# Second MLP contraction with stacked high and low weight halves, later splitting of the first hidden items, and an early Gelu table load

A Trainium2 kernel in raw Bass, reviewed for correctness before it was run.

## The reference

~~~python
import numpy as np
import jax
import jax.numpy as jnp
def _softmax(x, axis=-1):
    return jax.nn.softmax(x, axis=axis)
def _gelu(x):
    return jax.nn.gelu(x, approximate=True)
def _silu(x):
    return jax.nn.silu(x)
def _sigmoid(x):
    return jax.nn.sigmoid(x)
def _layernorm(x, axis=-1, eps=1e-5):
    m = jnp.mean(x, axis=axis, keepdims=True)
    v = jnp.var(x, axis=axis, keepdims=True)
    return (x - m) / jnp.sqrt(v + eps)
def _scatter_add(tgt, idx, src, axis=0):
    return tgt.at[idx].add(src)
def _segment_sum(src, seg, n):
    return jax.ops.segment_sum(src, seg, n)
kernel_name = 'mk_conv_seq_d1_conv_nchw192_0fdf91'
def setup_inputs(seed: int = 0):
    np.random.seed(seed)
    _w = jnp.asarray
    def _rec_inputs():
        import jax
        import jax.numpy as jnp
        _gk = jax.random.key(seed)
        x = 7.572e-06 + 1 * jax.random.normal(jax.random.fold_in(_gk, 1), (16, 192, 56, 56), jnp.float32)
        return x
    x = _rec_inputs()
    def _L0_conv_setup():
        import jax, jax.numpy as jnp
        import numpy as np
        DIM = 192
        HEADS = 6
        HD = DIM // HEADS
        WS = 7
        N = WS * WS
        SHIFT = 3
        HID = 768
        EPS = 1e-05
        SCALE = HD ** (-0.5)
        def _rel_pos_index():
            coords = np.stack(np.meshgrid(np.arange(WS), np.arange(WS), indexing='ij'))
            cf = coords.reshape(2, -1)
            rc = (cf[:, :, None] - cf[:, None, :]).transpose(1, 2, 0)
            rc[:, :, 0] += WS - 1
            rc[:, :, 1] += WS - 1
            rc[:, :, 0] *= 2 * WS - 1
            return rc.sum(-1)
        REL_IDX = jnp.asarray(_rel_pos_index().reshape(-1))
        def _attn_mask(H, W):
            img = np.zeros((H, W))
            sl = (slice(0, -WS), slice(-WS, -SHIFT), slice(-SHIFT, None))
            cnt = 0
            for hs in sl:
                for ws_ in sl:
                    img[hs, ws_] = cnt
                    cnt += 1
            m = img.reshape(H // WS, WS, W // WS, WS).transpose(0, 2, 1, 3).reshape(-1, N)
            diff = m[:, None, :] - m[:, :, None]
            return jnp.asarray(np.where(diff != 0, -100.0, 0.0).astype(np.float32))
        def _ln(x, g, b):
            mu = x.mean(-1, keepdims=True)
            var = ((x - mu) ** 2).mean(-1, keepdims=True)
            return (x - mu) * jax.lax.rsqrt(var + EPS) * g + b
        key = jax.random.key(seed)
        ks = jax.random.split(key, 8)
        s = 0.02
        return {'x': jax.random.normal(ks[0], (16, DIM, 56, 56), jnp.float32), 'qkv_w': jax.random.normal(ks[1], (3 * DIM, DIM), jnp.float32) * s, 'qkv_b': jnp.zeros((3 * DIM,), jnp.float32), 'proj_w': jax.random.normal(ks[2], (DIM, DIM), jnp.float32) * s, 'proj_b': jnp.zeros((DIM,), jnp.float32), 'rpb_table': jax.random.normal(ks[3], ((2 * WS - 1) ** 2, HEADS), jnp.float32) * s, 'norm1_g': jnp.ones((DIM,), jnp.float32), 'norm1_b': jnp.zeros((DIM,), jnp.float32), 'norm2_g': jnp.ones((DIM,), jnp.float32), 'norm2_b': jnp.zeros((DIM,), jnp.float32), 'fc1_w': jax.random.normal(ks[4], (HID, DIM), jnp.float32) * s, 'fc1_b': jnp.zeros((HID,), jnp.float32), 'fc2_w': jax.random.normal(ks[5], (DIM, HID), jnp.float32) * s, 'fc2_b': jnp.zeros((DIM,), jnp.float32)}
    _L0_conv_all = _L0_conv_setup()
    _L0_conv_in = {k: v for k, v in _L0_conv_all.items() if k in ('qkv_w', 'qkv_b', 'proj_w', 'proj_b', 'rpb_table', 'norm1_g', 'norm1_b', 'norm2_g', 'norm2_b', 'fc1_w', 'fc1_b', 'fc2_w', 'fc2_b', )}
    del _L0_conv_all
    return {
        "x": x,
        "L0_conv_qkv_w": _L0_conv_in["qkv_w"],
        "L0_conv_qkv_b": _L0_conv_in["qkv_b"],
        "L0_conv_proj_w": _L0_conv_in["proj_w"],
        "L0_conv_proj_b": _L0_conv_in["proj_b"],
        "L0_conv_rpb_table": _L0_conv_in["rpb_table"],
        "L0_conv_norm1_g": _L0_conv_in["norm1_g"],
        "L0_conv_norm1_b": _L0_conv_in["norm1_b"],
        "L0_conv_norm2_g": _L0_conv_in["norm2_g"],
        "L0_conv_norm2_b": _L0_conv_in["norm2_b"],
        "L0_conv_fc1_w": _L0_conv_in["fc1_w"],
        "L0_conv_fc1_b": _L0_conv_in["fc1_b"],
        "L0_conv_fc2_w": _L0_conv_in["fc2_w"],
        "L0_conv_fc2_b": _L0_conv_in["fc2_b"],
    }
def reference(x, L0_conv_qkv_w, L0_conv_qkv_b, L0_conv_proj_w, L0_conv_proj_b, L0_conv_rpb_table, L0_conv_norm1_g, L0_conv_norm1_b, L0_conv_norm2_g, L0_conv_norm2_b, L0_conv_fc1_w, L0_conv_fc1_b, L0_conv_fc2_w, L0_conv_fc2_b):
    import jax
    import jax.numpy as jnp
    def _L0_conv_ref(x, qkv_w, qkv_b, proj_w, proj_b, rpb_table, norm1_g, norm1_b, norm2_g, norm2_b, fc1_w, fc1_b, fc2_w, fc2_b):
        import jax, jax.numpy as jnp
        import numpy as np
        DIM = 192
        HEADS = 6
        HD = DIM // HEADS
        WS = 7
        N = WS * WS
        SHIFT = 3
        HID = 768
        EPS = 1e-05
        SCALE = HD ** (-0.5)
        def _rel_pos_index():
            coords = np.stack(np.meshgrid(np.arange(WS), np.arange(WS), indexing='ij'))
            cf = coords.reshape(2, -1)
            rc = (cf[:, :, None] - cf[:, None, :]).transpose(1, 2, 0)
            rc[:, :, 0] += WS - 1
            rc[:, :, 1] += WS - 1
            rc[:, :, 0] *= 2 * WS - 1
            return rc.sum(-1)
        REL_IDX = jnp.asarray(_rel_pos_index().reshape(-1))
        def _attn_mask(H, W):
            img = np.zeros((H, W))
            sl = (slice(0, -WS), slice(-WS, -SHIFT), slice(-SHIFT, None))
            cnt = 0
            for hs in sl:
                for ws_ in sl:
                    img[hs, ws_] = cnt
                    cnt += 1
            m = img.reshape(H // WS, WS, W // WS, WS).transpose(0, 2, 1, 3).reshape(-1, N)
            diff = m[:, None, :] - m[:, :, None]
            return jnp.asarray(np.where(diff != 0, -100.0, 0.0).astype(np.float32))
        def _ln(x, g, b):
            mu = x.mean(-1, keepdims=True)
            var = ((x - mu) ** 2).mean(-1, keepdims=True)
            return (x - mu) * jax.lax.rsqrt(var + EPS) * g + b
        B, C, H, W = x.shape
        nW = H // WS * (W // WS)
        x = jnp.transpose(x, (0, 2, 3, 1))
        shortcut = x
        xn = _ln(x, norm1_g, norm1_b)
        xs = jnp.roll(xn, (-SHIFT, -SHIFT), axis=(1, 2))
        xw = xs.reshape(B, H // WS, WS, W // WS, WS, C).transpose(0, 1, 3, 2, 4, 5).reshape(-1, N, C)
        qkv = (xw @ qkv_w.T + qkv_b).reshape(-1, N, 3, HEADS, HD)
        q, k, v = (qkv[:, :, 0], qkv[:, :, 1], qkv[:, :, 2])
        attn = jnp.einsum('bnhd,bmhd->bhnm', q * SCALE, k)
        rpb = rpb_table[REL_IDX].reshape(N, N, HEADS).transpose(2, 0, 1)
        attn = attn + rpb[None]
        mask = _attn_mask(H, W)
        attn = attn.reshape(B, nW, HEADS, N, N) + mask[None, :, None]
        attn = jax.nn.softmax(attn.reshape(-1, HEADS, N, N), axis=-1)
        out = jnp.einsum('bhnm,bmhd->bnhd', attn, v).reshape(-1, N, C)
        out = out @ proj_w.T + proj_b
        out = out.reshape(B, H // WS, W // WS, WS, WS, C).transpose(0, 1, 3, 2, 4, 5).reshape(B, H, W, C)
        out = jnp.roll(out, (SHIFT, SHIFT), axis=(1, 2))
        x = shortcut + out
        h = _ln(x, norm2_g, norm2_b)
        h = jax.nn.gelu(h @ fc1_w.T + fc1_b, approximate=False)
        h = h @ fc2_w.T + fc2_b
        x = x + h
        return jnp.transpose(x, (0, 3, 1, 2))
    def _gn(v, G=32, eps=1e-5):
        B_, C_, H_, W_ = v.shape
        g = v.reshape(B_, G, C_ // G, H_, W_)
        m = jnp.mean(g, axis=(2, 3, 4), keepdims=True)
        s = jnp.var(g, axis=(2, 3, 4), keepdims=True)
        return ((g - m) / jnp.sqrt(s + eps)).reshape(v.shape)
    def _ln_c(v, eps=1e-6):
        m = jnp.mean(v, axis=1, keepdims=True)
        s = jnp.var(v, axis=1, keepdims=True)
        return (v - m) / jnp.sqrt(s + eps)
    def _ln_t(v, eps=1e-5):
        m = jnp.mean(v, axis=-1, keepdims=True)
        s = jnp.var(v, axis=-1, keepdims=True)
        return (v - m) / jnp.sqrt(s + eps)
    def _to_tokens(v):
        B_, C_, H_, W_ = v.shape
        return v.reshape(B_, C_, H_ * W_).transpose(0, 2, 1)
    def _from_tokens(t, like):
        B_, C_, H_, W_ = like.shape
        return t.transpose(0, 2, 1).reshape(B_, C_, H_, W_)
    x = _L0_conv_ref(x, L0_conv_qkv_w, L0_conv_qkv_b, L0_conv_proj_w, L0_conv_proj_b, L0_conv_rpb_table, L0_conv_norm1_g, L0_conv_norm1_b, L0_conv_norm2_g, L0_conv_norm2_b, L0_conv_fc1_w, L0_conv_fc1_b, L0_conv_fc2_w, L0_conv_fc2_b)
    return x
_drawn_inputs = setup_inputs
def setup_inputs(seed=0):
    import zlib
    import numpy as np
    out = dict(_drawn_inputs(seed))
    spreads = {'L0_conv_qkv_b': (0.0, 0.333),
     'L0_conv_proj_b': (0.0, 0.1),
     'L0_conv_norm1_g': (1.0, 0.6),
     'L0_conv_norm1_b': (0.0, 0.8),
     'L0_conv_norm2_g': (1.0, 0.6),
     'L0_conv_norm2_b': (0.0, 0.8),
     'L0_conv_fc1_b': (0.0, 0.1),
     'L0_conv_fc2_b': (0.0, 0.1)}
    factors = {'L0_conv_qkv_w': 3.784, 'L0_conv_rpb_table': 26.72}
    for name, (base, spread) in spreads.items():
        noise = np.random.default_rng([zlib.crc32(name.encode()), seed]).standard_normal(out[name].shape)
        drawn = base * np.exp(spread * noise) if base else spread * noise
        out[name] = jnp.asarray(drawn.astype(out[name].dtype))
    for name, factor in factors.items():
        out[name] = (out[name] * factor).astype(out[name].dtype)
    return out
~~~

## The kernel before

This version passed the check below.

Parts that the change does not touch are left out, as marked.

~~~python
import concourse.bass as bass
from concourse import mybir
from contextlib import ExitStack
B, C, H, W = 16, 192, 56, 56
WS, SHIFT, HEADS, HID = 7, 3, 6, 768
EPS = 1e-5
HD = C // HEADS
N = WS * WS
NP = 64
NW = W // WS
NPAIR = NW // 2
T = WS * W
ROWS = H // WS
STRIPS = B * ROWS
PLAIN = B * (ROWS - 1)
CA, CB = 128, 64
PH = HEADS // 2
XG = T // 4
HT = HID // 128
QKV_SCALE, W_SCALE = 16.0, 64.0
SETUP_LOADS = 16 * 25
WIDE = 512
CUT = W - SHIFT
def swin_block(nc, x, w_qk, w_v, w_proj, w_fc1, w_fc2, b_qk, b_v, b_proj, b_fc1, b_fc2,
               g1, beta1, g2, beta2, rpb, mask, ident, out):
    f32, f16 = mybir.dt.float32, mybir.dt.float16
    ALU, ACT, AX = mybir.AluOpType, mybir.ActivationFunctionType, mybir.AxisListType
    ctx = ExitStack()
    with ctx:
        def sb(name, shape, dt=f32):
            return ctx.enter_context(nc.sbuf_tensor(name, shape, dt))
        def sem(name):
            return ctx.enter_context(nc.semaphore(name))
        ident_sb = sb("ident_sb", [128, 128])
        eps_sb = sb("eps_sb", [128, 4])
        power_sb = sb("power_sb", [128, 4])
        minus_sb = sb("minus_sb", [128, 4])
        g1_sb, beta1_sb = sb("g1_sb", [128, 2]), sb("beta1_sb", [128, 2])
        g2_sb, beta2_sb = sb("g2_sb", [128, 2]), sb("beta2_sb", [128, 2])
        stage_a = sb("stage_a", [128, 3 * C + HID + C])
        stage_b = sb("stage_b", [128, 3 * C + HID + C])
        stage_2 = sb("stage_2", [128, HT * C])
        NWT = 3 * C + HID + C
        OQK, OV, OF1, OPJ = 0, 2 * C, 3 * C, 3 * C + HID
        wa_hi, wa_lo = sb("wa_hi", [128, NWT], f16), sb("wa_lo", [128, NWT], f16)
        wb_hi, wb_lo = sb("wb_hi", [128, NWT], f16), sb("wb_lo", [128, NWT], f16)
        w2_hi, w2_lo = sb("w2_hi", [128, HT * C], f16), sb("w2_lo", [128, HT * C], f16)
        bias_in = sb("bias_in", [128, 5 + HT])
        bias = sb("bias", [128, 5 + HT])
        b_proj_sb = sb("b_proj_sb", [128, 2])
        b_fc2_sb = sb("b_fc2_sb", [128, 2])
        rpb_sb = sb("rpb_sb", [128, PH * N])
        mask_sb = sb("mask_sb", [128, 2, T])
        score_bias = sb("score_bias", [128, 2, PH, T])
        xa = [sb(f"xa{i}", [CA, T]) for i in range(2)]
        xb = [sb(f"xb{i}", [CB, T]) for i in range(2)]
        xw_a, xw_b = sb("xw_a", [CA, NW, NP]), sb("xw_b", [CB, NW, NP])
        stats1, mv1 = sb("stats1", [128, NPAIR, 6]), sb("mv1", [128, NPAIR, 2])
        var1, rstd1, shift1 = sb("var1", [128, 4]), sb("rstd1", [128, 4]), sb("shift1", [128, 4])
        xn_tok = sb("xn_tok", [128, NPAIR, C])
        xna_hi, xna_lo = sb("xna_hi", [CA, NW, NP], f16), sb("xna_lo", [CA, NW, NP], f16)
        xn3 = sb("xn3", [128, NW, NP], f16)
        q_hi, q_lo = sb("q_hi", [128, T], f16), sb("q_lo", [128, T], f16)
        k_hi, k_lo = sb("k_hi", [128, T], f16), sb("k_lo", [128, T], f16)
        q45_hi, q45_lo = sb("q45_hi", [64, T], f16), sb("q45_lo", [64, T], f16)
        k45_hi, k45_lo = sb("k45_hi", [64, T], f16), sb("k45_lo", [64, T], f16)
        v_hi, v_lo = sb("v_hi_sb", [128, NPAIR, C], f16), sb("v_lo_sb", [128, NPAIR, C], f16)
        logits = sb("logits", [128, PH, T])
        expd = sb("expd", [128, PH * NW, N])
        row_max, row_sum = sb("row_max", [128, PH * NW]), sb("row_sum", [128, PH * NW])
        row_inv = sb("row_inv", [128, PH * NW])
        probs = sb("probs", [128, PH, NW, NP])
        pt_hi_sb = sb("pt_hi_sb", [128, NPAIR, PH, 128], f16)
        pt_lo_sb = sb("pt_lo_sb", [128, NPAIR, PH, 128], f16)
        oa_hi, oa_lo = sb("oa_hi", [128, T], f16), sb("oa_lo", [128, T], f16)
        o3 = sb("o3", [128, T], f16)
        pj_a, pj_b = sb("pj_a", [CA, T]), sb("pj_b", [CB, T])
        x1_a = [sb(f"x1_a{i}", [CA, T]) for i in range(2)]
        x1_b = [sb(f"x1_b{i}", [CB, T]) for i in range(2)]
        stats2, mv2 = sb("stats2", [128, 4, 6]), sb("mv2", [128, 4, 2])
        var2, rstd2, shift2 = sb("var2", [128, 4]), sb("rstd2", [128, 4]), sb("shift2", [128, 4])
        x2_tok = sb("x2_tok", [XG, 4, C])
        x2a_hi, x2a_lo = sb("x2a_hi", [CA, T], f16), sb("x2a_lo", [CA, T], f16)
        x23 = sb("x23", [128, T], f16)
        gelu = sb("gelu", [128, 3, T])
        h_hi, h_lo = sb("h_hi", [128, HT, T], f16), sb("h_lo", [128, HT, T], f16)
        f2_a, f2_b = sb("f2_a", [CA, T]), sb("f2_b", [CB, T])
        out_a, out_b = sb("out_a", [CA, T]), sb("out_b", [CB, T])
        ps_s = ctx.enter_context(nc.psum_tensor("ps_s", [128, PH, WIDE], f32))
        ps_o = ctx.enter_context(nc.psum_tensor("ps_o", [128, 2, WIDE], f32))
        ps_w = ctx.enter_context(nc.psum_tensor("ps_w", [128, 3, WIDE], f32))
        weights_in = sem("weights_in")
        bias_full = sem("bias_full")
        weights_ready = sem("weights_ready")
        dve_chain = sem("dve_chain")
        consts_ready = sem("consts_ready")
        x_loaded = [sem("x_loaded0"), sem("x_loaded1")]
        xw_ready = sem("xw_ready")
        xt_full = sem("xt_full")
        aggr1 = sem("aggr1")
# ... lines 101 to 122 left out
        pj_full = sem("pj_full")
        pj_out = sem("pj_out")
        x1_ready = sem("x1_ready")
        x1t_full = sem("x1t_full")
        stat2_chain = sem("stat2_chain")
        aggr2 = sem("aggr2")
        rstd2_ready = sem("rstd2_ready")
        norm2 = sem("norm2")
        n2_full = sem("n2_full")
        x2_hi, x2_lo = sem("x2_hi"), sem("x2_lo")
        f1_full = sem("f1_full")
        gelu_done = sem("gelu_done")
        hh_done = sem("hh_done")
        h_ready = sem("h_ready")
        f2_full = sem("f2_full")
        f2_sum = sem("f2_sum")
        out_ready = sem("out_ready")
        out_stored = sem("out_stored")
        passed_pe, passed_dve = sem("passed_pe"), sem("passed_dve")
        def wait(eng, semaphore, value):
            if not isinstance(value, int) or value > 0:
                eng.wait_ge(semaphore, value)
        def alone(eng, marks):
            eng.sem_inc(marks, 1)
        KINDS = [("pt", 0, NPAIR, 1, (pt_hi, pt_lo), NPAIR), ("f1", 3, 2, 2, (gelu_done,), HT),
                 ("nt", 0, 2, 0, (xn_hi, xn_lo), 2), ("f1", 5, 1, 2, (gelu_done,), HT),
                 ("pj", 0, 2, 1, (pj_out,), 2), ("qk", 0, 3, 0, (qk_hi, qk_lo), 3),
                 ("v", 0, 2, 0, (v_hi_done, v_lo_done), 2), ("f2", 0, 2, 2, (f2_sum,), 2)]
        JOBS = [(k, first + i, lag, done, per) for k, first, n, lag, done, per in KINDS
                for i in range(n)]
        PLACE = {(k, i): p for p, (k, i, *_) in enumerate(JOBS)}
        assert len(JOBS) % 3 == 0
        def bank(kind, i):
            if kind == "f1" and i < 3:
                return ps_s[:, i, :]
            if kind == "n2":
                return ps_o[:, i, :]
            return ps_w[:, PLACE[kind, i] % 3, :]
        def wait_bank(eng, kind, i, t, stages):
# ... lines 162 to 164 left out
            for p, ago in before:
# ... lines 166 to 168 left out
                for semaphore in done:
                    wait(eng, semaphore, (t - ago - lag) * per + j + 1)
                return
        block = ctx.enter_context(nc.Block())
        def dram_rows(tensor, b, c0, c1, row, rows):
            return tensor[bass.ds(b, 1), c0:c1, row * W:(row + rows) * W].rearrange("b c n -> (b c) n")
        def strip_parts(i):
            return [(WS * i + SHIFT, 4, 0), ((WS * i + SHIFT + 4) % H, 3, 4 * W)]
        @block.sync
        def _(sp):
            def load(b, i, slot):
                for row, rows, at in strip_parts(i):
                    sp.dma_start(xa[slot][:, at:at + rows * W],
                                 dram_rows(x, b, 0, CA, row, rows)).then_inc(x_loaded[slot], 16)
                    sp.dma_start(xb[slot][:, at:at + rows * W],
                                 dram_rows(x, b, CA, C, row, rows)).then_inc(x_loaded[slot], 16)
            def store(b, i):
                for row, rows, at in strip_parts(i):
                    sp.dma_start(dram_rows(out, b, 0, CA, row, rows),
                                 out_a[:, at:at + rows * W]).then_inc(out_stored, 16)
                    sp.dma_start(dram_rows(out, b, CA, C, row, rows),
                                 out_b[:, at:at + rows * W]).then_inc(out_stored, 16)
            def step(s, this, later, slot):
                if later is not None:
                    sp.wait_ge(x1_ready, s + 2)
                    load(*later, slot)
                sp.wait_ge(out_ready, s + 1)
                store(*this)
            load(0, 0, 0)
# ... lines 198 to 223 left out
        def _(pe):
            def five(dst, lhs_rhs):
                for n, (lhs, rhs) in enumerate(lhs_rhs):
                    last = nc.tensor.matmul(dst, lhs, rhs, start=n == 0, stop=n == 4)
                return last
            def weights_moving(dst, a_hi, a_lo, three, col, n):
                cols = slice(col, col + n)
                return five(dst, [(a_hi, wa_hi[:, cols]), (a_hi, wa_lo[:, cols]),
                                  (a_lo, wa_hi[:, cols]), (three, wb_hi[:, cols]),
                                  (three, wb_lo[:, cols])])
            def weights_still(dst, a_hi, a_lo, three, col, n):
                cols = slice(col, col + n)
                return five(dst, [(wa_hi[:, cols], a_hi), (wa_hi[:, cols], a_lo),
# ... lines 237 to 247 left out
            last.then_inc(bias_full, 1)
            pe.wait_ge(weights_ready, 1)
            def to_tokens_1(t):
                pe.wait_ge(xw_ready, t + 1)
                wait(pe, s_biased, t)
                wait(pe, gelu_done, HT * (t - 2) + 2)
                for g in range(NPAIR):
                    dst = ps_s[:, g // 2, (g % 2) * C:(g % 2 + 1) * C]
# ... lines 256 to 287 left out
            def scores(t):
                pe.wait_ge(qk_hi, 3 * t + 3)
                pe.wait_ge(qk_lo, 3 * t + 3)
                wait(pe, gelu_done, HT * (t - 2) + 3)
                for w in range(NW):
                    win = slice(w * N, w * N + N)
# ... lines 294 to 333 left out
            def project(u, stages):
                pe.wait_ge(o_hi, 2 * u + 2)
                pe.wait_ge(o_lo, 2 * u + 2)
                for i, m in ((0, CA), (1, CB)):
                    wait_bank(pe, "pj", i, u + 1, stages)
                    weights_still(bank("pj", i)[0:m, 0:T], oa_hi[:, :], oa_lo[:, :], o3[:, :],
                                  OPJ + CA * i, m).then_inc(pj_full, 1)
            def to_tokens_2(u, slot):
                pe.wait_ge(x1_ready, u + 1)
                for g in range(4):
# ... lines 344 to 364 left out
                for j in range(3):
                    hidden_item(j)
            def hidden_item(j):
                weights_still(bank("f1", j)[:, 0:T], x2a_hi[:, :], x2a_lo[:, :], x23[:, :],
                              OF1 + 128 * j, 128).then_inc(f1_full, 1)
            def hidden_rest(m, items, stages):
                for j in items:
                    wait_bank(pe, "f1", j, m + 2, stages)
                    hidden_item(j)
            def contract(m, items, stages):
                if 0 in items:
                    for i in range(2):
                        wait_bank(pe, "f2", i, m + 2, stages)
                for j in items:
                    pe.wait_ge(h_ready, HT * m + j + 1)
                    for i, rows in ((0, CA), (1, CB)):
                        cols = slice(C * j + CA * i, C * j + CA * i + rows)
                        for n, (w2, hh) in enumerate(((w2_hi, h_hi), (w2_hi, h_lo), (w2_lo, h_hi))):
                            last = nc.tensor.matmul(bank("f2", i)[0:rows, 0:T], w2[:, cols],
                                                    hh[:, j, :], start=j == 0 and n == 0,
                                                    stop=j == HT - 1 and n == 2)
                        if j == HT - 1:
                            last.then_inc(f2_full, 1)
            def iteration(t, slot, stages=(0, 1, 2)):
                front, back, mlp = (n in stages for n in range(3))
                u, m = t - 1, t - 2
                if front:
                    to_tokens_1(t)
                if back:
                    turn_probs(u, stages)
                if mlp:
                    hidden_rest(m, (3, 4), stages)
                if back:
                    attend(u)
                if front:
                    to_channels_1(t, stages)
                if mlp:
                    hidden_rest(m, (5,), stages)
                if back:
                    project(u, stages)
                if front:
                    queries_keys(t, stages)
                    values(t, stages)
                if back:
                    to_tokens_2(u, 1 - slot)
                if front:
# ... lines 411 to 429 left out
        def _(act):
            ID = ACT.Identity
# ... lines 432 to 434 left out
            act.dma_start(stage_a[:, OPJ:NWT], w_proj[0:CA, :]).then_inc(weights_in, 16)
            for half in range(2):
                rows = slice(CB * half, CB * half + CB)
                act.dma_start(stage_b[rows, OQK:OV], w_qk[CA:C, :]).then_inc(weights_in, 16)
                act.dma_start(stage_b[rows, OV:OF1], w_v[CA:C, :]).then_inc(weights_in, 16)
                act.dma_start(stage_b[rows, OF1:OPJ], w_fc1[CA:C, :]).then_inc(weights_in, 16)
                act.dma_start(stage_b[rows, OPJ:NWT], w_proj[CA:C, :]).then_inc(weights_in, 16)
            act.dma_start(stage_2[:, :], w_fc2).then_inc(weights_in, 16)
            for dst, src in ((g1_sb, g1), (beta1_sb, beta1), (g2_sb, g2), (beta2_sb, beta2),
                             (b_proj_sb, b_proj), (b_fc2_sb, b_fc2), (rpb_sb, rpb),
                             (ident_sb, ident)):
                act.dma_start(dst[:, :], src).then_inc(weights_in, 16)
            act.dma_start(mask_sb[:, :, :], mask).then_inc(weights_in, 16)
            act.dma_start(bias_in[:, 0:3], b_qk).then_inc(weights_in, 16)
            act.dma_start(bias_in[:, 3:5], b_v).then_inc(weights_in, 16)
            act.dma_start(bias_in[:, 5:5 + HT], b_fc1).then_inc(weights_in, 16)
            act.wait_ge(weights_ready, 1)
            def normalise_1(t):
                act.wait_ge(rstd1_ready, t + 1)
                for g in range(NPAIR):
                    act.activation(xn_tok[:, g, :], ps_s[:, g // 2, (g % 2) * C:(g % 2 + 1) * C], ID,
                                   bias=shift1[:, g:g + 1], scale=rstd1[:, g:g + 1]).then_inc(norm1, 1)
            def probs_hi(u):
                for g in range(NPAIR):
                    act.wait_ge(pt_full, 4 * u + g + 1)
                    act.copy(pt_hi_sb[:, g, :, :], bank("pt", g)[:, 0:PH * 128]
                             .rearrange("p (a n) -> p a n", a=PH)).then_inc(pt_hi, 1)
            def attended_hi(u):
                act.wait_ge(o_full, u + 1)
                act.activation(oa_hi[:, :].rearrange("p (b n) -> p b n", b=2), ps_o[:, :, 0:T // 2], ID,
                               bias=bias[:, 3:4]).then_inc(o_hi, 1)
                act.activation(o3[0:CB, :].rearrange("p (b n) -> p b n", b=2),
                               ps_o[0:CB, :, T // 2:T], ID, bias=bias[0:CB, 4:5]).then_inc(o_hi, 1)
            def normed_hi_1(t):
                for i, m, dst in ((0, CA, xna_hi), (1, CB, xn3)):
                    act.wait_ge(nt_full, 2 * t + i + 1)
                    act.copy(dst[0:m, :, :], bank("nt", i)[0:m, :].rearrange("p (w n) -> p w n", w=NW)
                             ).then_inc(xn_hi, 1)
            def projected(u):
                for i, m, dst in ((0, CA, pj_a), (1, CB, pj_b)):
                    act.wait_ge(pj_full, 2 * u + i + 1)
                    wait(act, x1_ready, u)
                    rolled = dst[:, :].rearrange("p (r w b c) -> p b w r c", r=WS, b=2, c=WS)
                    src = bank("pj", i)[0:m, 0:T].rearrange("p (b w r c) -> p b w r c", b=2,
# ... lines 479 to 504 left out
            def normed_hi_2(u):
                for i, m, dst in ((0, CA, x2a_hi), (1, CB, x23)):
                    act.wait_ge(n2_full, 2 * u + i + 1)
                    act.copy(dst[0:m, :], bank("n2", i)[0:m, 0:T]).then_inc(x2_hi, 1)
            def activate(s, items):
                for j in items:
                    act.wait_ge(f1_full, HT * s + j + 1)
                    wait(act, h_ready, HT * s + j - 2)
                    act.activation(gelu[:, j % 3, :], bank("f1", j)[:, 0:T], ACT.Gelu,
                                   bias=bias[:, 5 + j:6 + j], scale=1.0 / W_SCALE
                                   ).then_inc(gelu_done, 1)
            def exponent(t):
                act.wait_ge(s_shifted, t + 1)
                wait(act, p_ready, t)
                act.activation(expd[:, :, :].rearrange("p a n -> p (a n)"),
                               logits[:, :, :].rearrange("p a n -> p (a n)"), ACT.Exp
                               ).then_inc(p_exp, 1)
            def iteration(t, stages=(0, 1, 2)):
# ... lines 523 to 528 left out
                if mlp:
                    activate(m, (3, 4))
                if back:
                    attended_hi(u)
                if front:
                    normed_hi_1(t)
                if mlp:
                    activate(m, (5,))
                if back:
                    projected(u)
                if front:
                    queries_keys_hi(t)
                    values_hi(t)
                if back:
                    normalise_2(u)
                if front:
                    exponent(t)
                if back:
                    normed_hi_2(u)
                    activate(u, (0, 1, 2))
            iteration(0, (0,))
            iteration(1, (0, 1))
            iteration(2)
            iteration(3)
            with act.Fori(4, STRIPS) as t:
                iteration(t)
            iteration(STRIPS, (1, 2))
            iteration(STRIPS + 1, (2,))
        @block.vector
        def _(dve):
            links = [0]
            def link(instruction):
                links[0] += 1
                instruction.then_inc(dve_chain, 1)
                dve.wait_ge(dve_chain, links[0])
# ... lines 564 to 567 left out
            for kind in range(2):
                for p in range(PH):
                    dve.tensor_tensor(
                        score_bias[:, kind, p, :].rearrange("p (w n) -> p w n", n=N),
                        mask_sb[:, kind, :].rearrange("p (w n) -> p w n", n=N),
                        rpb_sb[:, N * p:N * p + N].unsqueeze(1).to_broadcast([128, NW, N]), ALU.add)
            dve.wait_ge(bias_full, 1)
            for rows, lo, hi, scale in ((128, 0, 4, QKV_SCALE), (64, 4, 5, QKV_SCALE),
                                        (128, 5, 5 + HT, 1.0)):
                link(dve.tensor_tensor(bias[0:rows, lo:hi], ps_w[0:rows, 0, lo:hi],
                                       bias_in[0:rows, lo:hi], ALU.add))
                link(dve.tensor_scalar(bias[0:rows, lo:hi], bias[0:rows, lo:hi], scale, None,
                                       ALU.mult))
            for stage, hi_t, lo_t, part in ((stage_a, wa_hi, wa_lo, 0), (stage_b, wb_hi, wb_lo, 1)):
                for c0, c1, gain, scale in ((OQK, OF1, g1_sb, QKV_SCALE), (OF1, OPJ, g2_sb, W_SCALE),
                                            (OPJ, NWT, None, W_SCALE)):
                    s = stage[:, c0:c1]
                    if gain is None:
                        link(dve.tensor_scalar(s, s, scale, None, ALU.mult))
                    else:
                        link(dve.tensor_scalar(s, s, gain[:, part:part + 1], scale, ALU.mult,
                                               ALU.mult))
                    link(dve.tensor_copy(hi_t[:, c0:c1], s))
                    dve.tensor_tensor(lo_t[:, c0:c1], s, hi_t[:, c0:c1], ALU.subtract)
            link(dve.tensor_scalar(stage_2[:, :], stage_2[:, :], W_SCALE, None, ALU.mult))
            link(dve.tensor_copy(w2_hi[:, :], stage_2[:, :]))
            dve.tensor_tensor(w2_lo[:, :], stage_2[:, :], w2_hi[:, :], ALU.subtract
                              ).then_inc(weights_ready, 1)
            def to_windows(t, slot, count):
                dve.wait_ge(x_loaded[slot], count)
                wait(dve, xt_full, 2 * t)
                for src, dst in ((xa[slot], xw_a), (xb[slot], xw_b)):
                    rows = src[:, :].rearrange("p (r c) -> p r c", r=WS)
                    wins = dst[:, :, 0:N].rearrange("p w (r c) -> p w r c", r=WS)
                    dve.tensor_copy(wins[:, 0:NW - 1], rows[:, :, SHIFT:SHIFT + T // WS - WS]
                                    .rearrange("p r (w c) -> p w r c", c=WS))
                    dve.tensor_copy(wins[:, NW - 1, :, 0:WS - SHIFT], rows[:, :, W - WS + SHIFT:W])
                    last = dve.tensor_copy(wins[:, NW - 1, :, WS - SHIFT:WS], rows[:, :, 0:SHIFT])
                last.then_inc(xw_ready, 1)
            def statistics(rows, full, t, banks, stats, mv, chain, done):
                for g in range(4):
                    if g % 2 == 0:
                        dve.wait_ge(full, 2 * t + g // 2 + 1)
# ... lines 611 to 618 left out
            def probs_lo(u):
                for g in range(NPAIR):
                    dve.wait_ge(pt_hi, 4 * u + g + 1)
                    dve.tensor_tensor(pt_lo_sb[:, g, :, :], bank("pt", g)[:, 0:PH * 128]
                                      .rearrange("p (a n) -> p a n", a=PH), pt_hi_sb[:, g, :, :],
                                      ALU.subtract).then_inc(pt_lo, 1)
            def attended_lo(u):
                dve.wait_ge(o_hi, 2 * u + 2)
                dve.scalar_tensor_tensor(oa_lo[:, :].rearrange("p (b n) -> p b n", b=2),
                                         ps_o[:, :, 0:T // 2], bias[:, 3:4],
                                         oa_hi[:, :].rearrange("p (b n) -> p b n", b=2),
                                         ALU.add, ALU.subtract).then_inc(o_lo, 1)
                dve.scalar_tensor_tensor(o3[CB:128, :].rearrange("p (b n) -> p b n", b=2),
                                         ps_o[0:CB, :, T // 2:T], bias[0:CB, 4:5],
                                         o3[0:CB, :].rearrange("p (b n) -> p b n", b=2),
                                         ALU.add, ALU.subtract).then_inc(o_lo, 1)
            def normed_lo_1(t):
                dve.wait_ge(xn_hi, 2 * t + 1)
                dve.tensor_tensor(xna_lo[:, :, :], bank("nt", 0).rearrange("p (w n) -> p w n", w=NW),
                                  xna_hi[:, :, :], ALU.subtract).then_inc(xn_lo, 1)
                dve.wait_ge(xn_hi, 2 * t + 2)
                dve.tensor_tensor(xn3[CB:128, :, :],
                                  bank("nt", 1)[0:CB, :].rearrange("p (w n) -> p w n", w=NW),
                                  xn3[0:CB, :, :], ALU.subtract).then_inc(xn_lo, 1)
            def queries_keys_lo(t):
                for i, hi, lo in ((0, q_hi, q_lo), (1, k_hi, k_lo)):
                    dve.wait_ge(qk_hi, 3 * t + i + 1)
                    dve.scalar_tensor_tensor(lo[:, :], bank("qk", i)[:, 0:T], bias[:, i:i + 1],
                                             hi[:, :], ALU.add, ALU.subtract).then_inc(qk_lo, 1)
                dve.wait_ge(qk_hi, 3 * t + 3)
                dve.scalar_tensor_tensor(q45_lo[:, :], bank("qk", 2)[0:64, 0:T], bias[0:64, 2:3],
                                         q45_hi[:, :], ALU.add, ALU.subtract)
                dve.scalar_tensor_tensor(k45_lo[:, :], bank("qk", 2)[64:128, 0:T],
                                         bias[64:128, 2:3], k45_hi[:, :], ALU.add,
                                         ALU.subtract).then_inc(qk_lo, 1)
            def values_lo(t):
                for i in range(2):
# ... lines 656 to 660 left out
            def normed_lo_2(u):
                dve.wait_ge(x2_hi, 2 * u + 1)
                dve.tensor_tensor(x2a_lo[:, :], bank("n2", 0)[:, 0:T], x2a_hi[:, :],
                                  ALU.subtract).then_inc(x2_lo, 1)
                dve.wait_ge(x2_hi, 2 * u + 2)
                dve.tensor_tensor(x23[CB:128, :], bank("n2", 1)[0:CB, 0:T], x23[0:CB, :],
                                  ALU.subtract).then_inc(x2_lo, 1)
            def logits_and_max(t, kind):
                dve.wait_ge(s_full, t + 1)
                wait(dve, p_exp, t)
                dve.scalar_tensor_tensor(logits[:, :, :], ps_s[:, :, 0:T],
                                         HD ** -0.5 / (QKV_SCALE * QKV_SCALE),
                                         score_bias[:, kind, :, :], ALU.mult, ALU.add
                                         ).then_inc(s_biased, 1)
                dve.wait_ge(s_biased, t + 1)
                dve.tensor_reduce(row_max[:, :], logits[:, :, :].rearrange("p a (w n) -> p (a w) n", n=N),
                                  AX.X, ALU.max).then_inc(s_max, 1)
            def split_hidden(s, items):
                for j in items:
                    dve.wait_ge(gelu_done, HT * s + j + 1)
                    dve.tensor_copy(h_hi[:, j, :], gelu[:, j % 3, :]).then_inc(hh_done, 1)
                    dve.wait_ge(hh_done, HT * s + j + 1)
                    dve.tensor_tensor(h_lo[:, j, :], gelu[:, j % 3, :], h_hi[:, j, :],
                                      ALU.subtract).then_inc(h_ready, 1)
            def row_sums(t):
                dve.wait_ge(p_exp, t + 1)
                dve.tensor_reduce(row_sum[:, :], expd[:, :, :], AX.X, ALU.add).then_inc(p_sum, 1)
                dve.wait_ge(p_sum, t + 1)
                dve.reciprocal(row_inv[:, :], row_sum[:, :]).then_inc(p_inv, 1)
            def contracted(m, slot):
                for i, rows, x1, dst in ((0, CA, x1_a[slot], f2_a), (1, CB, x1_b[slot], f2_b)):
                    dve.wait_ge(f2_full, 2 * m + i + 1)
                    if i == 0:
                        wait(dve, out_ready, m)
                    dve.scalar_tensor_tensor(dst[:, :], bank("f2", i)[0:rows, 0:T], 1.0 / W_SCALE,
                                             x1[:, :], ALU.mult, ALU.add).then_inc(f2_sum, 1)
            def iteration(t, slot, kind, stages=(0, 1, 2), count=None):
                front, back, mlp = (n in stages for n in range(3))
                u, m = t - 1, t - 2
                if front:
                    statistics(128, xt_full, t, ps_s, stats1, mv1, stat1_chain, aggr1)
                if back:
                    probs_lo(u)
                if mlp:
                    split_hidden(m, (3, 4))
                if back:
                    attended_lo(u)
                if front:
                    normed_lo_1(t)
                if mlp:
                    split_hidden(m, (5,))
                if front:
                    queries_keys_lo(t)
                    values_lo(t)
                if back:
                    statistics(XG, x1t_full, u, ps_o, stats2, mv2, stat2_chain, aggr2)
                if front:
                    logits_and_max(t, kind)
                if count is not None:
                    to_windows(t + 1, 1 - slot, count)
                if back:
                    normed_lo_2(u)
                if front:
                    row_sums(t)
                if mlp:
                    contracted(m, slot)
                if back:
                    split_hidden(u, (0, 1, 2))
            to_windows(0, 0, 64)
            def pairs(t, kind):
                iteration(t, 0, kind, count=32 * t + 64)
                iteration(t + 1, 1, kind, count=32 * t + 128)
            iteration(0, 0, 0, (0,), count=64)
            iteration(1, 1, 0, (0, 1), count=128)
            pairs(2, 0)
            with dve.Fori(4, PLAIN, 2) as t:
                pairs(t, 0)
            with dve.Fori(PLAIN, STRIPS - 2, 2) as t:
                pairs(t, 1)
            iteration(STRIPS - 2, 0, 1, count=32 * STRIPS)
            iteration(STRIPS - 1, 1, 1)
            iteration(STRIPS, 0, 1, (1, 2))
            iteration(STRIPS + 1, 1, 1, (2,))
        @block.gpsimd
        def _(pool):
            pool.memset(eps_sb[:, :], EPS)
            pool.memset(power_sb[:, :], -0.5)
            pool.memset(minus_sb[:, :], -1.0)
            pool.memset(probs[:, :, :, :], 0.0).then_inc(consts_ready, 1)
            pool.wait_ge(consts_ready, 1)
            def inverse_deviation(rows, t, aggr, mv, var, rstd, shift, chain, ready):
                pool.wait_ge(aggr, t + 1)
                pool.tensor_tensor(var[0:rows, :], mv[0:rows, :, 1], eps_sb[0:rows, :], ALU.add)
                pool.tensor_tensor(shift[0:rows, :], mv[0:rows, :, 0], minus_sb[0:rows, :],
                                   ALU.mult).then_inc(pool_chain, 1)
                pool.wait_ge(pool_chain, chain + 1)
                pool.tensor_tensor(rstd[0:rows, :], var[0:rows, :], power_sb[0:rows, :],
                                   ALU.pow).then_inc(pool_chain, 1)
                pool.wait_ge(pool_chain, chain + 2)
                pool.tensor_tensor(shift[0:rows, :], shift[0:rows, :], rstd[0:rows, :],
                                   ALU.mult).then_inc(ready, 1)
            def residual(u, slot):
                wait(pool, f2_sum, 2 * (u - 1))
                pool.wait_ge(pj_out, 2 * u + 2)
                for pj, xs, x1 in ((pj_a, xa[slot], x1_a[slot]), (pj_b, xb[slot], x1_b[slot])):
                    pj_r, x_r, x1_r = (a[:, :].rearrange("p (r c) -> p r c", r=WS)
                                       for a in (pj, xs, x1))
                    pool.tensor_tensor(x1_r[:, :, SHIFT:W], pj_r[:, :, 0:CUT], x_r[:, :, SHIFT:W],
                                       ALU.add)
                    last = pool.tensor_tensor(x1_r[:, :, 0:SHIFT], pj_r[:, :, CUT:W],
                                              x_r[:, :, 0:SHIFT], ALU.add)
                last.then_inc(x1_ready, 1)
            def subtract_max(t):
                pool.wait_ge(s_max, t + 1)
                rows = logits[:, :, :].rearrange("p a (w n) -> p (a w) n", n=N)
                pool.tensor_tensor(rows, rows, row_max[:, :].unsqueeze(2)
                                   .to_broadcast([128, PH * NW, N]), ALU.subtract
                                   ).then_inc(s_shifted, 1)
            def normalise(t):
                pool.wait_ge(p_inv, t + 1)
                wait(pool, pt_full, 4 * t)
                pool.tensor_tensor(probs[:, :, :, 0:N].rearrange("p a w n -> p (a w) n"),
                                   expd[:, :, :], row_inv[:, :].unsqueeze(2)
                                   .to_broadcast([128, PH * NW, N]), ALU.mult
                                   ).then_inc(p_ready, 1)
            def finish(m):
                for i, rows, f2, dst in ((0, CA, f2_a, out_a), (1, CB, f2_b, out_b)):
                    pool.wait_ge(f2_sum, 2 * m + i + 1)
                    if i == 0:
                        wait(pool, out_stored, 64 * m)
                    last = pool.tensor_tensor(dst[:, :], f2[:, :], b_fc2_sb[0:rows, i:i + 1]
                                              .to_broadcast([rows, T]), ALU.add)
                last.then_inc(out_ready, 1)
            def iteration(t, slot, stages=(0, 1, 2), chain=0):
                front, back, mlp = (n in stages for n in range(3))
                u, m = t - 1, t - 2
# ... lines 797 to 816 left out
def kernel(x, L0_conv_qkv_w, L0_conv_qkv_b, L0_conv_proj_w, L0_conv_proj_b, L0_conv_rpb_table,
# ... lines 818 to 870 left out
    args = [nc.dram_tensor(f"in_{k}", a.shape, mybir.dt.from_np(a.dtype), kind="ExternalInput").ap()
            for k, a in arrays.items()]
    result = nc.dram_tensor("out_dram", (B, C, H * W), mybir.dt.float32, kind="ExternalOutput").ap()
# ... lines 874 to 877 left out
~~~

## The change

The 64-row part of the second MLP matmul used only half of the array's columns and took three passes per hidden item. The change stacks the high and low weight halves side by side in `w2_both`, so two 128-column passes form all products, and the Vector engine adds the two 64-row halves while it scales and adds the residual. The split of hidden items 0 to 2 moves from the end of one iteration to the start of the next, so the Vector engine does not wait for Gelu there. A one-element Gelu on a small `warm` tile loads the activation table before the real inputs arrive.

~~~diff
--- before.py
+++ after.py
@@ -44,8 +44,9 @@
         OQK, OV, OF1, OPJ = 0, 2 * C, 3 * C, 3 * C + HID
         wa_hi, wa_lo = sb("wa_hi", [128, NWT], f16), sb("wa_lo", [128, NWT], f16)
         wb_hi, wb_lo = sb("wb_hi", [128, NWT], f16), sb("wb_lo", [128, NWT], f16)
         w2_hi, w2_lo = sb("w2_hi", [128, HT * C], f16), sb("w2_lo", [128, HT * C], f16)
+        w2_both = sb("w2_both", [128, HT, 128], f16)
         bias_in = sb("bias_in", [128, 5 + HT])
         bias = sb("bias", [128, 5 + HT])
         b_proj_sb = sb("b_proj_sb", [128, 2])
         b_fc2_sb = sb("b_fc2_sb", [128, 2])
@@ -81,8 +82,9 @@
         var2, rstd2, shift2 = sb("var2", [128, 4]), sb("rstd2", [128, 4]), sb("shift2", [128, 4])
         x2_tok = sb("x2_tok", [XG, 4, C])
         x2a_hi, x2a_lo = sb("x2a_hi", [CA, T], f16), sb("x2a_lo", [CA, T], f16)
         x23 = sb("x23", [128, T], f16)
+        warm = sb("warm", [1, 2])
         gelu = sb("gelu", [128, 3, T])
         h_hi, h_lo = sb("h_hi", [128, HT, T], f16), sb("h_lo", [128, HT, T], f16)
         f2_a, f2_b = sb("f2_a", [CA, T]), sb("f2_b", [CB, T])
         out_a, out_b = sb("out_a", [CA, T]), sb("out_b", [CB, T])
@@ -134,8 +136,9 @@
         gelu_done = sem("gelu_done")
         hh_done = sem("hh_done")
         h_ready = sem("h_ready")
         f2_full = sem("f2_full")
+        f2_half = sem("f2_half")
         f2_sum = sem("f2_sum")
         out_ready = sem("out_ready")
         out_stored = sem("out_stored")
         passed_pe, passed_dve = sem("passed_pe"), sem("passed_dve")
@@ -376,16 +379,21 @@
                     for i in range(2):
                         wait_bank(pe, "f2", i, m + 2, stages)
                 for j in items:
                     pe.wait_ge(h_ready, HT * m + j + 1)
-                    for i, rows in ((0, CA), (1, CB)):
-                        cols = slice(C * j + CA * i, C * j + CA * i + rows)
-                        for n, (w2, hh) in enumerate(((w2_hi, h_hi), (w2_hi, h_lo), (w2_lo, h_hi))):
-                            last = nc.tensor.matmul(bank("f2", i)[0:rows, 0:T], w2[:, cols],
-                                                    hh[:, j, :], start=j == 0 and n == 0,
-                                                    stop=j == HT - 1 and n == 2)
-                        if j == HT - 1:
-                            last.then_inc(f2_full, 1)
+                    cols = slice(C * j, C * j + CA)
+                    for n, (w2, hh) in enumerate(((w2_hi, h_hi), (w2_hi, h_lo), (w2_lo, h_hi))):
+                        last = nc.tensor.matmul(bank("f2", 0)[:, 0:T], w2[:, cols], hh[:, j, :],
+                                                start=j == 0 and n == 0,
+                                                stop=j == HT - 1 and n == 2)
+                    if j == HT - 1:
+                        last.then_inc(f2_full, 1)
+                    for n, hh in enumerate((h_hi, h_lo)):
+                        last = nc.tensor.matmul(bank("f2", 1)[:, 0:T], w2_both[:, j, :], hh[:, j, :],
+                                                start=j == 0 and n == 0,
+                                                stop=j == HT - 1 and n == 1)
+                    if j == HT - 1:
+                        last.then_inc(f2_full, 1)
             def iteration(t, slot, stages=(0, 1, 2)):
                 front, back, mlp = (n in stages for n in range(3))
                 u, m = t - 1, t - 2
                 if front:
@@ -448,8 +456,9 @@
             act.dma_start(bias_in[:, 0:3], b_qk).then_inc(weights_in, 16)
             act.dma_start(bias_in[:, 3:5], b_v).then_inc(weights_in, 16)
             act.dma_start(bias_in[:, 5:5 + HT], b_fc1).then_inc(weights_in, 16)
             act.wait_ge(weights_ready, 1)
+            act.wait_ge(consts_ready, 1)
             def normalise_1(t):
                 act.wait_ge(rstd1_ready, t + 1)
                 for g in range(NPAIR):
                     act.activation(xn_tok[:, g, :], ps_s[:, g // 2, (g % 2) * C:(g % 2 + 1) * C], ID,
@@ -544,8 +553,9 @@
                 if front:
                     exponent(t)
                 if back:
                     normed_hi_2(u)
+                    act.activation(warm[:, 1:2], warm[:, 0:1], ACT.Gelu)
                     activate(u, (0, 1, 2))
             iteration(0, (0,))
             iteration(1, (0, 1))
             iteration(2)
@@ -590,10 +600,13 @@
                     link(dve.tensor_copy(hi_t[:, c0:c1], s))
                     dve.tensor_tensor(lo_t[:, c0:c1], s, hi_t[:, c0:c1], ALU.subtract)
             link(dve.tensor_scalar(stage_2[:, :], stage_2[:, :], W_SCALE, None, ALU.mult))
             link(dve.tensor_copy(w2_hi[:, :], stage_2[:, :]))
-            dve.tensor_tensor(w2_lo[:, :], stage_2[:, :], w2_hi[:, :], ALU.subtract
-                              ).then_inc(weights_ready, 1)
+            link(dve.tensor_tensor(w2_lo[:, :], stage_2[:, :], w2_hi[:, :], ALU.subtract))
+            for half, part in enumerate((w2_hi, w2_lo)):
+                last = dve.tensor_copy(w2_both[:, :, CB * half:CB * half + CB],
+                                       part[:, :].rearrange("p (j c) -> p j c", j=HT)[:, :, CA:C])
+            last.then_inc(weights_ready, 1)
             def to_windows(t, slot, count):
                 dve.wait_ge(x_loaded[slot], count)
                 wait(dve, xt_full, 2 * t)
                 for src, dst in ((xa[slot], xw_a), (xb[slot], xw_b)):
@@ -687,23 +700,28 @@
                 dve.tensor_reduce(row_sum[:, :], expd[:, :, :], AX.X, ALU.add).then_inc(p_sum, 1)
                 dve.wait_ge(p_sum, t + 1)
                 dve.reciprocal(row_inv[:, :], row_sum[:, :]).then_inc(p_inv, 1)
             def contracted(m, slot):
-                for i, rows, x1, dst in ((0, CA, x1_a[slot], f2_a), (1, CB, x1_b[slot], f2_b)):
-                    dve.wait_ge(f2_full, 2 * m + i + 1)
-                    if i == 0:
-                        wait(dve, out_ready, m)
-                    dve.scalar_tensor_tensor(dst[:, :], bank("f2", i)[0:rows, 0:T], 1.0 / W_SCALE,
-                                             x1[:, :], ALU.mult, ALU.add).then_inc(f2_sum, 1)
+                dve.wait_ge(f2_full, 2 * m + 1)
+                wait(dve, out_ready, m)
+                dve.scalar_tensor_tensor(f2_a[:, :], bank("f2", 0)[:, 0:T], 1.0 / W_SCALE,
+                                         x1_a[slot][:, :], ALU.mult, ALU.add).then_inc(f2_sum, 1)
+                dve.wait_ge(f2_full, 2 * m + 2)
+                dve.scalar_tensor_tensor(f2_b[:, :], bank("f2", 1)[0:CB, 0:T], 1.0 / W_SCALE,
+                                         x1_b[slot][:, :], ALU.mult, ALU.add
+                                         ).then_inc(f2_half, 1)
+                dve.wait_ge(f2_half, m + 1)
+                dve.scalar_tensor_tensor(f2_b[:, :], bank("f2", 1)[CB:128, 0:T], 1.0 / W_SCALE,
+                                         f2_b[:, :], ALU.mult, ALU.add).then_inc(f2_sum, 1)
             def iteration(t, slot, kind, stages=(0, 1, 2), count=None):
                 front, back, mlp = (n in stages for n in range(3))
                 u, m = t - 1, t - 2
                 if front:
                     statistics(128, xt_full, t, ps_s, stats1, mv1, stat1_chain, aggr1)
                 if back:
                     probs_lo(u)
                 if mlp:
-                    split_hidden(m, (3, 4))
+                    split_hidden(m, (0, 1, 2, 3, 4))
                 if back:
                     attended_lo(u)
                 if front:
                     normed_lo_1(t)
@@ -723,10 +741,8 @@
                 if front:
                     row_sums(t)
                 if mlp:
                     contracted(m, slot)
-                if back:
-                    split_hidden(u, (0, 1, 2))
             to_windows(0, 0, 64)
             def pairs(t, kind):
                 iteration(t, 0, kind, count=32 * t + 64)
                 iteration(t + 1, 1, kind, count=32 * t + 128)
@@ -745,8 +761,9 @@
         def _(pool):
             pool.memset(eps_sb[:, :], EPS)
             pool.memset(power_sb[:, :], -0.5)
             pool.memset(minus_sb[:, :], -1.0)
+            pool.memset(warm[:, :], 0.0)
             pool.memset(probs[:, :, :, :], 0.0).then_inc(consts_ready, 1)
             pool.wait_ge(consts_ready, 1)
             def inverse_deviation(rows, t, aggr, mv, var, rstd, shift, chain, ready):
                 pool.wait_ge(aggr, t + 1)
~~~

## The check

The check is the build for the chip, then a run in the instruction-level simulator with its race detector on. The run must end, and the outputs must be finite and agree with the reference within bounds. The ways it can end:

A. it passes
B. a data race: two accesses to the same memory (SBUF, PSUM or DRAM) that nothing orders, a PSUM bank conflict among them
C. a semaphore race: a wait that different increments can meet, or an increment or clear that is not ordered with a wait and can change what the wait sees
D. deadlock or hang: instructions wait on each other for ever, whether the build finds the cycle, the simulator stops, or the run times out
E. NaN or inf turns up in an output or on the way
F. wrong values: finite, but they differ from the reference by more than the check allows
G. a read of memory that was never written or still holds another tile's data, or an access out of bounds
H. the build refuses the kernel: no space, an operand or instruction that the hardware rules do not allow, or a check of the builder such as low-precision accumulation
I. the chip stops the program with an error

## The review, before the run

**Moved split (deadlock, reuse).** `split_hidden(u, (0, 1, 2))` at the end of iteration t becomes part of `split_hidden(m, (0, 1, 2, 3, 4))` in iteration t+1, where m = t-1 is the same strip. Items still run 0 to 5 per strip, so the counts `HT * s + j + 1` on `hh_done` and `h_ready` hold. Strip 0 is split in iteration 2. Strip 127 is split in `iteration(STRIPS + 1, 1, 1, (2,))`.

Waits that the later split could close into a cycle:
- ACT `activate(m, (3, 4))` needs `h_ready` at 6m+1 and 6m+2. DVE supplies these after `statistics` and `probs_lo(u)`. Those need ACT's `probs_hi(u)` and PE's `turn_probs(u)`, and both precede the dependent work in their own streams.
- ACT `activate(u, (0, 1, 2))` needs up to 6u, which is item 5 of strip m. DVE splits that in the middle of the same iteration.
- PE `to_tokens_1` waits on `gelu_done`, not on `h_ready`.
- PE `contract(m, …)` takes the f2 banks, last in `JOBS`. It does not appear before `to_tokens_2`, so its `h_ready` waits come after the PE work that DVE needs.

Overwriting `h_hi` and `h_lo` for the next strip still follows `contracted`, which waits `f2_full` at 2m+2. The three `gelu` slots keep their explicit `h_ready` wait.

**PSUM banks.** f2 items are places 16 and 17, so banks 1 and 2 of `ps_w`. Item 1 now fills all 128 partitions. `wait_bank` guards the whole bank, with v item 0 (place 14) as the prior user. The next user is pt 2, which waits `f2_sum` at 2m+2. That increment is now on the second DVE read of the bank, so neither half is overwritten early. The accumulation groups sit in separate banks, each with one `start` and one `stop`.

**`contracted`.** `f2_full` still gets two increments per strip, and so does `f2_sum`. `f2_half` gets one, and `dve.wait_ge(f2_half, m + 1)` orders the write of `f2_b` before the second instruction reads it. Pool reads `f2_b` only at 2m+2. `wait(dve, out_ready, m)` still protects both f2 buffers. `residual`'s reuse of `x1_b` waits `f2_sum`, which comes after the first half has read it.

**Operand placement.** The last add reads PSUM at partition 64 and SBUF at partition 0. `k45_lo` already mixes `bank("qk", 2)[64:128, 0:T]` with `k45_hi` at partition 0 and passed. The two SBUF inputs rule is not involved, since only one tensor input is in SBUF. Input and output are the same access pattern.

**`w2_both`.** Each source slice is `CA:C`, 64 columns, copied to columns 0–63 and 64–127. The `w2_lo` subtract is now linked before it is read. `weights_ready` sits on the final copy; the first copy is earlier on the same engine, the pattern `to_windows` uses.

**`warm`.** Pool fills both elements before the `probs` memset that raises `consts_ready`, and ACT now waits for it. Repeated ACT writes to column 1 have no semaphore of their own. They are ordered through the following `gelu_done`, DVE's `h_ready`, and the next iteration's `activate(m, (3, 4))` wait. The input is zero and the result is unused. The default bias follows the Exp call.

**Space.** `w2_both` takes 1,536 bytes per partition. All tiles come to roughly 135 KiB, below the usable SBUF size of about 208 KiB given in the Trainium skill's "SBUF — State Buffer". One more semaphore is harmless.

**Numerics.** Rows 0–63 hold w_hi·(h_hi+h_lo) and rows 64–127 hold w_lo·(h_hi+h_lo). Each is scaled by 1/64 and the residual is added once. This adds the low-by-low term, so accuracy does not drop.

**Least trust:** the moved split, because part of PE's iteration and of `wait_bank` is not shown. The visible order leaves no cycle.

Chances: A 91%, B 3%, C 1%, D 2%, E 0.5%, F 1%, G 0.5%, H 1%, I 0%.

Forecast: A.

## The result

The version passed the check.

## Which parts matter

Each of these was run through the same check:

- the change without its part at lines 380 to 452 (from `for i, rows in ((0, CA), (1, CB)):`) of the kernel before: gave wrong values ("output 0 (16, 192, 56, 56): relative error 1.634e-01 (under 2e-2 is asked for); farthest at (15, 128, 53, 20): 1.3037164211273193 for -0.6097357273101807")
- the change without its part at lines 548 to 595 (from `activate(u, (0, 1, 2))`) of the kernel before: read memory that it had not written, or went out of bounds ("RuntimeError: Attempt to read data for sbuf tensor w2_both (id: 23) accessed memory that's uninitialized")
- the change without its part at lines 691 to 705 (from `for i, rows, x1, dst in ((0, CA, x1_a[slot], f2_a), (1, CB, x1_b[slot]`) of the kernel before: deadlocked ("DeadlockException: Deadlock detected! / simulate(): machine quiescent with 27 timeline(s) still parked — deadlock: /   core 0 I-1689: parked on SemWait { wait: SyncWait { sync_type: semaphore, id: 149, ant_name: Some("gelu_done"), wait_mode: sem_ge_imm, wait_value: Some(4), wait_reg: None }, receive_overhead_ns: 12 }")

## Why

**The moved split.** DVE no longer runs `split_hidden(u, (0, 1, 2))` at the end of an iteration. It runs `split_hidden(m, (0, 1, 2, 3, 4))` in the next one, for the same strip, so each strip still yields six `hh_done` and six `h_ready` increments in item order.

The run without the part at lines 691 to 705 shows how much hangs on this, because there the old split was gone and the new one was absent.
- ACT, iteration 1: `activate(u, (0, 1, 2))` for strip 0 has thresholds -2, -1 and 0, so it waits for no `h_ready` and raises `gelu_done` to 3.
- ACT, iteration 2: `activate(m, (3, 4))` starts with item 3, which needs `h_ready` at 1.
- DVE, iteration 2: the old `split_hidden(m, (3, 4))` starts by waiting for `gelu_done` at 4. No earlier DVE code has raised `h_ready`.

ACT's Gelu of item 3 therefore waits for DVE's first split, and DVE waits for that Gelu. The message prints `gelu_done` with `wait_value: Some(4)`. It does not name the engine, and a bank wait on PE might carry the same value, but either waits for that same Gelu.

With the change, DVE first splits items 0, 1 and 2, which need only `gelu_done` 1 to 3. This releases ACT.

**Both halves of the f2 bank.** The second f2 item has place 17, so it uses bank 2 of `ps_w`, last used by v item 0 at place 14 when the front stage runs, and by f1 item 5 at place 8 in the last two iterations. The new matmul with `w2_both[:, j, :]` writes all 128 rows, and DVE adds rows 0–63 and 64–127.

The run without the part at lines 380 to 452 kept DVE's second add while PE wrote only 64 rows. It gave wrong values, farthest at channel 128, the first channel of the 64-row half. Rows 64–127 then held the bank's earlier contents, which fits that location.

**Filling `w2_both`.** Two copies take columns `CA:C` of `w2_hi` and `w2_lo`. The preceding `w2_lo` subtract is now inside `link`, so it has finished when the copies read it, and the last copy raises `weights_ready`. Without the part at lines 548 to 595 the simulator stopped on an uninitialised read of `w2_both`. A subtract left outside `link` would have left no semaphore wait between its write and the copy that reads it (not run).

**`f2_b` in two steps.** `dve.wait_ge(f2_half, m + 1)` stands between the write of `f2_b` and its read. The Trainium skill's "VectorE: DVE Perf Modes" reports stale reads between Vector instructions without such a semaphore.

For the 64-row half, `f2_sum` rises on the second add and not on the first. This holds back both Pool's read of `f2_b` in `finish` and the next user of bank 2, which is pt item 2 whenever the back stage runs. Had the first add raised it, both could have started too early (not run).

**`warm`.** Pool writes it before raising `consts_ready`. ACT's first read is in iteration 1. By then `exponent(0)` has waited for `s_shifted`, which Pool raises only after its own wait on `consts_ready`, so the new `act.wait_ge(consts_ready, 1)` is a second guard. The run without lines 380 to 452 lacked that wait too. It reached the output comparison and reported no race or unwritten read of `warm`.

**Numerics.** Both halves are scaled by 1/64 and the residual is added once. The only new product is low by low.

**Not settled.** The parts left out are bundles, so no run isolates `f2_half`, the link, the dummy Gelu or the place of the `f2_sum` increment. Nothing shown measures speed.

## On a chip

The pass does not show whether the dummy Gelu hides the table switch; the Trainium skill's "ScalarE: Activation LUTs" gives about 2.66 µs for a switch to a different set and says that the compiler back end places the loads, but no timing is shown. It is also no measurement of Gelu's accuracy on a chip; on that page the result comes from fitted tables.

## The review in hindsight

The forecast was right. The deciding steps were the increment count for the moved split ("Items still run 0 to 5 per strip") and the observation that the `f2_sum` increment "is now on the second DVE read of the bank". Runs with parts left out bear on both areas: one deadlocked around the split, and one gave wrong values once rows 64–127 of the f2 bank were no longer written by the f2 group, though that run does not test the place of the increment.

The review listed the waits that could close a cycle but did not work out strip 0, where the thresholds -2, -1 and 0 let ACT run ahead by exactly three hidden-item Gelus. That count would have shown why DVE must split item 0 before it waits for item 3's Gelu.

It also credited the order of `warm` to the new `consts_ready` wait ("and ACT now waits for it"). The visible `act.wait_ge(s_shifted, t + 1)` in `exponent`, together with Pool's own wait, already orders it. This made no difference to the outcome.

## What to carry to other kernels

When a step moves to another iteration, count the first trip's semaphore values on both sides: here a producer three items ahead needed the consumer's first increment before its fourth item. When a matmul and its reader change shape together, check that every PSUM row read is written by this group, because an earlier user's rows can give finite wrong values with no other error. A new weight layout needs its fill finished before the semaphore that releases its reader.
